# A change to a kernel

A Trainium2 kernel in raw Bass. Each change is traced through the code before it is run; then its result is given, and at the end why.

## The inputs

The reference program's inputs, by name, type and shape:

~~~text
x: float32 [1354, 128]
adj: float32 [1354, 1354]
L0_gnn_W: float32 [128, 128]
L0_gnn_B: float32 [128]
L0_ffn_Wg: float32 [128, 8]
L0_ffn_bg: float32 [8]
L0_ffn_bias: float32 [8]
L0_ffn_W1: float32 [8, 128, 256]
L0_ffn_b1: float32 [8, 256]
L0_ffn_W2: float32 [8, 256, 128]
L0_ffn_b2: float32 [8, 128]
L1_gnn_gat_W: float32 [3, 128, 128]
L1_gnn_gat_a: float32 [3, 256, 1]
L1_gnn_edge_Wih: float32 [384, 128]
L1_gnn_edge_Whh: float32 [384, 128]
L1_gnn_edge_bih: float32 [384]
L1_gnn_edge_bhh: float32 [384]
L1_gnn_node_Wih: float32 [384, 128]
L1_gnn_node_Whh: float32 [384, 128]
L1_gnn_node_bih: float32 [384]
L1_gnn_node_bhh: float32 [384]
L1_ffn_router_w: float32 [8, 128]
L1_ffn_w1: float32 [8, 341, 128]
L1_ffn_w2: float32 [8, 128, 341]
L1_ffn_w3: float32 [8, 341, 128]
~~~

## The kernel

This version passes the check below. Parts that the changes do not touch are left out, as marked.

~~~python
from contextlib import ExitStack
import concourse.bass as bass
from concourse import mybir
F32 = mybir.dt.float32
F32R = mybir.dt.float32r
BF16 = mybir.dt.bfloat16
I32 = mybir.dt.int32
U32 = mybir.dt.uint32
ALU = mybir.AluOpType
ACT = mybir.ActivationFunctionType
AX = mybir.AxisListType
P = 128
N = 1354
T = -(-N // P)
NP = T * P
CW = 512
C = -(-N // CW)
E = 8
H0 = 256
M0 = H0 // P
H1 = 341
HP = -(-H1 // 3)
HT = [(k * HP, min(HP, H1 - k * HP)) for k in range(3)]
WALL = 2 * H1 + len(HT) * P
GROUPS = [(0, 6), (6, T)]
CAP = [b - a for a, b in GROUPS]
BLOCKS = [(2 * (min(N, b * P) - a * P) + E * (P - 1)) // P for a, b in GROUPS]
SPARE = [n - -(-2 * (min(N, b * P) - a * P) // P) for n, (a, b) in zip(BLOCKS, GROUPS)]
TABLE = [E * n + m for n, m in zip(CAP, SPARE)]
BLOCK = [(g, i) for g in range(2) for i in range(BLOCKS[g])]
NB = len(BLOCK)
XRING = 8
AHEAD = 4
YRING = 6
# ... lines 35 to 41 stand in the diff
PARTS = 3
BUCKET = 104.0
BUCKETS = 40
BELOW = 832.0
ABOVE = 16.0
ROUND = 12582912.0
HUGE = 1.0e38
NO_EDGE = -9.0e15
def rows(t):
    return min(P, N - t * P)
def width(c):
    return min(CW, N - c * CW)
def cols(c):
    return slice(c * CW, c * CW + width(c))
def tiles(c):
    return range(c * CW // P, min(T, (c + 1) * CW // P))
def group(t):
    return int(t >= GROUPS[1][0])
def runs(c):
    own = tiles(c)
    cut = [(g, max(a, own[0]), min(b, own[-1] + 1)) for g, (a, b) in enumerate(GROUPS)]
    return [(g, a, b) for g, a, b in cut if a < b]
TILES0 = C * E * M0
LAG0 = 3
RING0 = 6
UNITS_C = -(-T // 2)
UNITS = C * UNITS_C
RINGY = 7
RINGT = 2
def unit(g):
    c, u = divmod(g, UNITS_C)
    return c, 2 * u, min(2, T - 2 * u)
PE0 = {
    1: [("turn", 0), ("v",)], 3: [("unit", 6)], 4: [("unit", 7)], 6: [("unit", 8)], 7: [("unit", 9)], 11: [("unit", 10), ("unit", 11)],
    12: [("mean", 1, 1)], 13: [("var", 1, 1)], 15: [("logits", 1)], 17: [("turn", 1)], 18: [("unit", 12)], 19: [("mean", 2, 0)],
    20: [("var", 2, 0), ("unit", 13)], 22: [("unit", 14)], 23: [("unit", 15)], 24: [("unit", 16), ("unit", 17)], 26: [("mean", 1, 2)],
    28: [("var", 1, 2)], 30: [("logits", 2)], 32: [("htok", 0)], 33: [("turn", 2), ("hw", 0)], 34: [("hw", 1)], 35: [("hw", 2)], 36: [("hw", 3)],
    37: [("mean", 2, 1)], 38: [("var", 2, 1)], 41: [("htok", 1)], 42: [("hw", 4)], 43: [("hw", 5)], 45: [("hw", 6)], 46: [("hw", 7)]}
ACT0 = {
    0: [("sq", 9), ("ln", 9), ("arg", 7), ("exp", 7), ("inv", 9)], 2: [("arg", 8), ("sq", 10), ("ln", 10), ("inv", 10)], 3: [("exp", 8)],
    4: [("arg", 9), ("exp", 9)], 5: [("sq", 11), ("ln", 11), ("inv", 11)], 6: [("sq", 12), ("arg", 10), ("ln", 12), ("exp", 10), ("inv", 12)],
    7: [("arg", 11)], 8: [("exp", 11), ("sq", 13), ("ln", 13), ("inv", 13)], 12: [("center", 1, 1)], 13: [("var", 1, 1)], 14: [("neg", 0)],
    15: [("rank", 1), ("sq", 14), ("ln", 14), ("inv", 14)], 16: [("sq", 15), ("ln", 15), ("inv", 15)], 17: [("arg", 12), ("exp", 12)],
    18: [("sq", 16), ("arg", 13), ("ln", 16), ("exp", 13), ("inv", 16)],
    19: [("center", 2, 0), ("sq", 17), ("arg", 14), ("ln", 17), ("exp", 14), ("inv", 17)], 20: [("arg", 15), ("exp", 15), ("neg", 1)],
    21: [("var", 2, 0), ("arg", 16), ("exp", 16), ("neg", 2)], 22: [("arg", 17), ("exp", 17)], 23: [("neg", 3), ("neg", 4)], 25: [("neg", 5)],
    26: [("neg", 6)], 27: [("center", 1, 2), ("neg", 7)], 28: [("var", 1, 2), ("neg", 8)], 31: [("rank", 2), ("neg", 9)], 32: [("htok", 0)],
    33: [("hw", 0), ("neg", 10)], 34: [("hw", 1)], 35: [("hw", 2)], 36: [("hw", 3)], 37: [("center", 2, 1)], 38: [("var", 2, 1)], 39: [("htok", 1)],
    41: [("hw", 4)], 43: [("hw", 5)], 45: [("hw", 6)], 46: [("hw", 7)]}
DVE0 = {
    0: [("sign", 8), ("cut", 7), ("mult", 8)], 1: [("step", 8), ("sign", 9)], 2: [("v",), ("mult", 9)], 3: [("step", 9), ("cut", 8)],
    4: [("sign", 10), ("mult", 10), ("step", 10)], 5: [("cut", 9)], 6: [("sign", 11), ("mult", 11), ("step", 11)], 7: [("cut", 10)],
    8: [("sign", 12), ("mult", 12)], 9: [("cut", 11), ("step", 12)], 10: [("sign", 13), ("mult", 13)],
    11: [("x1", 1), ("center", 1, 1), ("step", 13)], 13: [("scale", 1, 1)], 15: [("rank", 1), ("sign", 14), ("turn", 1)],
    16: [("cut", 12), ("mult", 14)], 17: [("cut", 13), ("x2", 0)], 18: [("step", 14), ("sign", 15)],
    19: [("center", 2, 0), ("mult", 15), ("step", 15), ("sign", 16)], 20: [("mult", 16), ("cut", 14), ("step", 16)],
    21: [("cut", 15), ("sign", 17), ("mult", 17)], 22: [("scale", 2, 0), ("step", 17), ("cut", 16)], 23: [("diag", 0), ("cut", 17)],
    25: [("x1", 2), ("center", 1, 2), ("diag", 1)], 26: [("diag", 2)], 27: [("diag", 3), ("diag", 4), ("diag", 5)], 28: [("scale", 1, 2)],
    29: [("diag", 6), ("diag", 7)], 30: [("rank", 2), ("diag", 8), ("turn", 2)], 31: [("diag", 9), ("diag", 10)], 32: [("mask", 0)],
    33: [("x2", 1), ("mask", 1)], 34: [("mask", 2)], 35: [("mask", 3)], 36: [("mask", 4)], 37: [("center", 2, 1)], 38: [("scale", 2, 1)],
    39: [("mask", 5)], 40: [("split", 0), ("mask", 6), ("mask", 7)], 42: [("mask", 8)], 43: [("mask", 9)], 46: [("split", 1)], 47: [("mask", 10)]}
LN_ORDER = [(1, 0)]
LN_ORDER += [x[1:] for q in range(C * E * M0) for x in PE0.get(q, []) if x[0] == "mean"]
LN_ORDER += [(2, C - 1)] + [(3, c) for c in range(C)]
LN_AT = {key: n for n, key in enumerate(LN_ORDER)}
MAIN_PE = {
    (0, 0): [("spread", 3)], (0, 1): [("spread", 4)], (0, 2): [("spread", 5)], (0, 3): [("turned", 1)], (0, 4): [("spread", 6), ("gates", 0, 1)],
    (0, 5): [("spread", 7)], (0, 6): [("spread", 8)], (0, 7): [("turned", 2)], (0, 9): [("mid", 0, 1)], (1, 7): [("gates", 0, 2)],
    (1, 10): [("mid", 0, 2)], (2, 1): [("turned", 3)], (2, 9): [("turned", 4)], (2, 10): [("turned", 5), ("gates", 1, 0)], (3, 3): [("mid", 1, 0)],
    (3, 10): [("turned", 6)], (4, 0): [("turned", 7)], (4, 4): [("turned", 8), ("mean", 3, 0)], (4, 7): [("var", 3, 0)], (4, 10): [("logits", 3)],
    (5, 1): [("ztok", 0)], (5, 3): [("prefix", 0)], (6, 0): [("gates", 1, 1)], (6, 2): [("mid", 1, 1)], (6, 8): [("mean", 3, 1)],
    (7, 0): [("var", 3, 1)], (7, 4): [("logits", 4)], (7, 5): [("ztok", 1)], (7, 7): [("prefix", 1)]}
MAIN_DVE = {
    (0, 0): [("blend", 0, 0)], (0, 4): [("add", 0, 0)], (1, 0): [("mid", 0, 1)], (1, 4): [("blend", 0, 1)], (1, 6): [("add", 0, 1)],
    (1, 7): [("top", 1)], (2, 0): [("share", 1)], (2, 1): [("rest", 1, 0)], (2, 2): [("rest", 1, 1)], (2, 4): [("mid", 0, 2)],
    (2, 6): [("blend", 0, 2)], (2, 7): [("add", 0, 2)], (2, 10): [("top", 2)], (3, 3): [("share", 2)], (3, 4): [("rest", 2, 0)],
    (3, 8): [("mid", 1, 0)], (3, 10): [("rest", 2, 1)], (4, 1): [("blend", 1, 0)], (4, 4): [("add", 1, 0)], (4, 8): [("center", 3, 0)],
    (5, 0): [("scale", 3, 0)], (5, 3): [("scores", 3), ("ranks", 3), ("picks", 3)], (5, 5): [("weights", 3)], (5, 7): [("slots", 3)],
    (6, 5): [("mid", 1, 1)], (6, 7): [("blend", 1, 1)], (6, 9): [("add", 1, 1)], (7, 1): [("center", 3, 1)], (7, 5): [("scale", 3, 1)],
    (7, 8): [("scores", 4), ("ranks", 4), ("picks", 4)], (7, 10): [("weights", 4)], (8, 1): [("slots", 4)], (8, 3): [("starts", 0)], (8, 6): [("list", 0)]}
MAIN_ACT = [
    ("spread", 3), ("spread", 4), ("spread", 5), ("turned", 1), ("spread", 6), ("spread", 7), ("gates", 0, 1), ("spread", 8), ("new", 0, 1),
    ("turned", 2), ("gates", 0, 2), ("factor", 1), ("part", 1, 0), ("part", 1, 1), ("part", 1, 2), ("turned", 3), ("new", 0, 2), ("turned", 4),
    ("factor", 2), ("support", 0), ("gates", 1, 0), ("part", 2, 0), ("turned", 5), ("part", 2, 1), ("new", 1, 0), ("part", 2, 2), ("table",),
    ("turned", 6), ("turned", 7), ("turned", 8), ("center", 3, 0), ("var", 3, 0), ("rank", 3), ("ztok", 0), ("support", 1), ("table", "tanh"),
    ("gates", 1, 1), ("new", 1, 1), ("table",), ("center", 3, 1), ("var", 3, 1), ("rank", 4), ("ztok", 1)]
PRE_ACT = [("support", 2), ("gates", 1, 2)]
PRE_DVE = [("mid_r", 1, 2)]
PE1A = {0: [("mid", 1, 2)], 6: [("logits", 5)]}
PE1B = {2: [("mean", 3, 2)], 3: [("var", 3, 2)], 6: [("ztok", 2)], 8: [("prefix", 2)], 10: [("xtok", 0)], 11: [("xtok", 1)], 12: [("xtok", 2)]}
ACT1A = {0: [("new", 1, 2)], 4: [("table",)], 7: [("table", "tanh")]}
ACT1B = {2: [("center", 3, 2)], 4: [("var", 3, 2), ("table", "silu")], 7: [("rank", 5), ("table", "silu"), ("ztok", 2)],
         10: [("xtok", 0)], 11: [("xtok", 1)], 12: [("xtok", 2)]}
DVE1A = {0: [("mid_n", 1, 2)], 1: [("blend", 1, 2), ("add", 1, 2)]}
DVE1B = {2: [("center", 3, 2)], 4: [("scale", 3, 2)], 6: [("scores", 5), ("ranks", 5), ("picks", 5)], 7: [("weights", 5)], 8: [("slots", 5)],
         9: [("starts", 1)], 10: [("list", 1)]}
DVE1B.setdefault(FETCH - AHEAD + 3, []).append(("combine", 0, 0))
ALONE = 3
CONSTS1 = 12
PARTS1 = [(GROUPS[1][0], 8), (8, T)]
SENDS = {6: [(t, j) for t in tiles(C - 1) for j in range(2)]}
def pair(b):
    return b % 2 if b >= ALONE else 0
def build(nc, xT_d, adjT_d, W_d, B_d, Wg_d, bg_d, bias_d, W1_d, b1_d, W2_d, b2_d,
          gW_d, gWT_d, ga_d, eWih_d, eWhh_d, ebih_d, ebhh_d, nWih_d, nWhh_d, nbih_d, nbhh_d,
          rw_d, w1_d, w3_d, w2_d, out_d, xg0_d, xg1_d, yg0_d, yg1_d):
    with ExitStack() as ctx:
        def sb(name, shape, dt=F32):
            return ctx.enter_context(nc.sbuf_tensor(name, shape, dt))
        def sem(name):
            return ctx.enter_context(nc.semaphore(name))
        def place(slot, bytes_, variants):
            out = []
            for variant in variants:
                used = 0
                with ExitStack() as inner:
                    for name, shape, dt in variant:
                        tensor = inner.enter_context(nc.sbuf_tensor(name, shape, dt))
                        if not name.startswith("pad"):
                            out.append(tensor)
                        n = 2 if dt == BF16 else 4
                        for d in shape[1:]:
                            n *= d
                        used += n
                assert used <= bytes_, (slot, used, bytes_)
            sb(slot, [P, bytes_ // 4])
            return out
        xT = sb("xT", [P, N])
        zT = sb("zT", [P, NP])
        gruw = sb("gruw", [P, 2, 3 * P])
        (regL, regLr) = place("slotL", 6 * CW * 4, [
            [("regL", [P, 6 * CW], F32)],
            [("regLr", [P, 6 * CW], F32R)],
        ])
        regR = sb("regR", [P, 1030])
        ident = sb("ident", [P, P])
        sel6 = sb("sel6", [P, 6])
        sel16f = sb("sel16f", [P, E])
        sel16 = sb("sel16", [P, E], F32R)
        tri = sb("tri", [P, E, E])
        one = sb("one", [P, 1])
        zero = sb("zero", [P, 1])
        meanw = sb("meanw", [P, 1])
        eps = sb("eps", [P, 1])
        above = sb("above", [P, 1])
        tiny = sb("tiny", [P, 1])
        rowW = sb("rowW", [1, P])
        cmat = sb("cmat", [P, P])
        gate_bias = sb("gate_bias", [P, 2, E])
        rstd = sb("rstd", [P, 3, T])
        gru_b = sb("gru_b", [P, 2, 2, 3])
        gru_c = sb("gru_c", [P, 2, 4])
        b1c = sb("b1c", [P, E * M0])
        ga = sb("ga", [P, 2 * K])
        u18 = sb("u18", [P, T, 2, 18], BF16)
        dcol = sb("dcol", [P, T])
        rt = sb("rt", [P, 4, 4 * E])
        g16 = sb("g16", [P, 4, 16], F32R)
        rs = sb("rs", [P, 2, 4])
        negsum = sb("negsum", [P, T])
        negtot = sb("negtot", [P, 1])
        flag = sb("flag", [1, 2], I32)
        gen = sb("gen", [P, 1])
        rw = sb("rw", [P, E])
        identb = sb("identb", [P, P], BF16)
        sel6b = sb("sel6b", [P, 6], BF16)
        bucket_no = sb("bucket_no", [P, BUCKETS])
        bucket_col = sb("bucket_col", [P, 3])
        (adjT, x3tok, picked_y, answer) = place("slotA", T * N * 4, [
            [("adjT", [P, T, N], F32)],
            [("x3tok", [P, T, P], F32), ("picked_y", [P, 2, T, P], F32), ("answer", [P, T, P], F32)],
        ])
        (y_units, msg, zhi, zlo, masks, wc, s_sum, wall, rowx, before, oneb, slot) = place("slotB", 43648, [
            [("y_units", [P, RINGY, 2, CW], F32), ("msg", [P, T, P], F32), ("zhi", [P, 2, CW], F32R), ("zlo", [P, 2, CW], F32R)],
            [("masks", [P, T, N], BF16), ("wc", [P, T, PARTS, K * BUCKETS], BF16), ("s_sum", [P, T, K * BUCKETS], F32)],
            [("wall", [P, E, WALL], F32), ("rowx", [P, OWN, 2, XW], F32), ("before", [P, P], BF16), ("oneb", [P, 2], BF16), ("slot", [P, T, 2], U32)],
        ])
        (W1hi, W1lo, W2s, hr_ring, GT0, Wl0, Wg, wcat, gWT, b2x, b2hi, b2lo, nsT, ge, pr_ring, xblk, xturned, hbuf, hturned, mk, ecap, bno, cmp, shares1,
         place1, t1, floor1, chosen, spot, place_no, red1, row_no, wall_at, unused, goes) = place("slotC", 46144, [
            [("W1hi", [P, E, H0], F32R), ("W1lo", [P, E, H0], F32R), ("W2s", [P, E, M0, P], F32),
             ("hr_ring", [P, RING0, CW], F32), ("GT0", [P, 2, CW], F32R), ("Wl0", [P, P], F32), ("Wg", [P, E], F32),
             ("wcat", [P, 3 * P + 6], F32), ("gWT", [P, K, P], F32), ("b2x", [P, P], F32), ("b2hi", [P, P], F32R),
             ("b2lo", [P, P], F32R)],
            [("nsT", [P, N], F32), ("ge", [P, 4, CW], F32), ("pr_ring", [P, 7, CW], F32), ("xblk", [P, XRING, XW], F32),
# ... lines 226 to 314 left out
        names = """x_in adjT_in0 adjT_in1 adjT_in2 adjT_first0 adjT_first1 adjT_first2 wts0_in gate_in W1_in ffn0_in gat_in gru_in
            out_done const_raw const_set zpad_set pad_zero sel16_set wc0_ps wc0_set center_ps square_set rows_ps rows_act rows_dve
            tables_in tables_const picked pos_ps pos_read weighed slot_set list_set xtok_ps xtok_set sent0 sent1
# ... lines 318 to 342 left out
        def _(sp):
# ... lines 344 to 383 left out
            for g in range(2):
                n = TABLE[g] * XW
# ... lines 386 to 403 left out
                    sp.wait_ge(s["list_set"], g + 1)
                    sp.wait_ge(s[f"sent{g}"], 32 * (GROUPS[g][1] - GROUPS[g][0]))
                at(sp, "xt_ps", b - AHEAD + 1)
                at(sp, "y_set", b - XRING + 1)
                row = sp.value_load(row_no[0:1, b:b + 1], min_val=0, max_val=(TABLE[g] - 1) * P)
                sp.dma_start(xblk[:, b % XRING, :], xg_d[g][bass.ds(row, P), :]).then_inc(s[f"xb_in{b % AHEAD}"], 16)
            for b in range(NB):
                block_load(b)
                if b == FETCH:
                    for i in range(YRING):
                        sp.wait_ge(s[f"y_out{i}"], 16 * len(range(i, BLOCKS[0], YRING)))
                    for j in range(2):
                        sp.dma_start(*fetched(0, j)).then_inc(s["got0"], 16)
            full = GROUPS[0][1]
            sp.wait_ge(s["answered"], 1)
            sp.dma_start(out_d[0:full * P, :].rearrange("(t p) d -> p t d", p=P), answer[:, 0:full, :]).then_inc(s["out_done"], 16)
            for i in range(YRING):
                sp.wait_ge(s[f"y_out{i}"], 16 * len(range(i, NB, YRING)))
            sp.dma_start(*fetched(1, 0)).then_inc(s["got0"], 16)
            half = PARTS1[0][1]
            sp.wait_ge(s["answered"], 2)
            sp.dma_start(out_d[full * P:half * P, :].rearrange("(t p) d -> p t d", p=P), answer[:, full:half, :]).then_inc(s["out_done"], 16)
            sp.wait_ge(s["answered"], 3)
            sp.dma_start(out_d[half * P:(T - 1) * P, :].rearrange("(t p) d -> p t d", p=P), answer[:, half:T - 1, :]).then_inc(s["out_done"], 16)
            sp.dma_start(out_d[(T - 1) * P:N, :], answer[0:rows(T - 1), T - 1, :]).then_inc(s["out_done"], 16)
            sp.wait_ge(s["out_done"], 64)
        @block.gpsimd
        def _(pool):
            pool.memset(zeros[:, :], 0.0).then_inc(s["zpad_set"], 1)
            raw = [(ident[:, :], 0.0), (sel6[:, :], 0.0), (sel16f[:, :], 0.0), (tri[:, :, :], 1.0), (one[:, :], 1.0), (zero[:, :], 0.0),
                   (meanw[:, :], 1.0 / P), (eps[:, :], 1.0e-5), (above[:, :], ABOVE), (tiny[:, :], 1.0e-19)]
            for ap, value in raw:
                pool.memset(ap, value).then_inc(s["const_raw"], 1)
            pool.iota(bucket_no[:, :], pattern=[[1, BUCKETS]], base=1, channel_multiplier=0,
                      allow_small_or_imprecise_dtypes=True).then_inc(s["const_raw"], 1)
            pool.iota(bucket_col[:, 0:1], pattern=[[1, 1]], base=1, channel_multiplier=1,
                      allow_small_or_imprecise_dtypes=True).then_inc(s["const_raw"], 1)
            pool.memset(zT[:, N:NP], 0.0).then_inc(s["zpad_set"], 1)
            pool.memset(squares[:, N:NP], 0.0).then_inc(s["zpad_set"], 1)
            pool.wait_ge(s["const_raw"], len(raw) + 2)
            pool.affine_select(out=ident[:, :], in_=ident[:, :], compare_op=ALU.not_equal, fill=1.0,
                               base=0, pattern=[[-1, P]], channel_multiplier=1).then_inc(s["const_set"], 1)
            pool.wait_ge(s["const_set"], 1)
            pool.tensor_scalar(cmat[:, :], ident[:, :], 1.0 / P, None, ALU.subtract).then_inc(s["zpad_set"], 1)
            pool.affine_select(out=tri[:, :, :], in_=tri[:, :, :], compare_op=ALU.is_gt, fill=0.0,
                               base=0, pattern=[[1, E], [-1, E]], channel_multiplier=0).then_inc(s["const_set"], 1)
            n = 2
            for ap, k, parts in ((sel16f, E, 2), (sel6, 6, PARTS)):
                for part in range(parts):
                    pool.affine_select(out=ap[:, :], in_=ap[:, :], compare_op=ALU.not_equal, fill=1.0, base=-k * part,
                                       pattern=[[-1, k]], channel_multiplier=1).then_inc(s["const_set"], 1)
                    n += 1
                    pool.wait_ge(s["const_set"], n)
            pool.tensor_copy(identb[:, :], ident[:, :]).then_inc(s["const_set"], 1)
            pool.tensor_scalar(bucket_col[:, 1:2], bucket_col[:, 0:1], BUCKETS + 0.5, float(BUCKETS), ALU.is_gt, ALU.mult).then_inc(s["bins_set"], 1)
            pool.tensor_scalar(bucket_col[:, 2:3], bucket_col[:, 0:1], 2 * BUCKETS + 0.5, float(BUCKETS), ALU.is_gt, ALU.mult).then_inc(s["bins_set"], 1)
            pool.wait_ge(s["bins_set"], 2)
            pool.tensor_tensor(bucket_col[:, 1:2], bucket_col[:, 1:2], bucket_col[:, 2:3], ALU.add).then_inc(s["bins_set"], 1)
            pool.wait_ge(s["bins_set"], 3)
            pool.tensor_tensor(bucket_col[:, 0:1], bucket_col[:, 1:2], bucket_col[:, 0:1], ALU.subtract).then_inc(s["bins_set"], 1)
            pool.tensor_copy(sel6b[:, :], sel6[:, :]).then_inc(s["const_set"], 1)
            pool.memset(b2x[:, :], 0.0).then_inc(s["pad_zero"], 1)
            pool.tensor_copy(GT0[:, :, :].rearrange("p i n -> p (i n)"), zero[:, 0:1].to_broadcast([P, 2 * CW])).then_inc(s["pad_zero"], 1)
            pool.wait_ge(s["w_ready"], UNITS)
            for t in range(T):
                r = rows(t)
                blk = adjT[0:r, t, t * P:t * P + r]
                pool.wait_ge(s["dcol_set"], t + 1)
                pool.wait_ge(s["neg_acc"], t + 1)
                pool.affine_select(out=blk, in_=blk, compare_op=ALU.not_equal, fill=0.0, base=0, pattern=[[-1, r]],
                                   channel_multiplier=1).then_inc(s["offdiag_set"], 1)
            pool.wait_ge(s["b_free"], 1)
            pool.memset(before[:, :], 1.0).then_inc(s["tables_const"], 1)
            pool.memset(oneb[:, :], 1.0).then_inc(s["tables_const"], 1)
            for g in range(2):
                pool.iota(ecap[:, GROUPS[g][0]:GROUPS[g][1], :], pattern=[[0, CAP[g]], [CAP[g] * P, E]], base=0, channel_multiplier=0,
                          allow_small_or_imprecise_dtypes=True).then_inc(s["tables_const"], 1)
            for i, step in enumerate((1, P)):
                pool.iota(bno[:, i, :], pattern=[[step, max(BLOCKS)]], base=0, channel_multiplier=0,
                          allow_small_or_imprecise_dtypes=True).then_inc(s["tables_const"], 1)
            pool.wait_ge(s["tables_const"], 6)
            pool.affine_select(out=before[:, :], in_=before[:, :], compare_op=ALU.is_gt, fill=0.0, base=0, pattern=[[1, P]],
                               channel_multiplier=-1).then_inc(s["tables_const"], 1)
            pool.iota(rowx[:, :, :, P:P + 1].rearrange("p t j o -> p t (j o)"), pattern=[[P, OWN], [IDS, 2]], base=FIRST, channel_multiplier=1,
                      allow_small_or_imprecise_dtypes=True).then_inc(s["tables_const"], 1)
            pool.iota(unused[:, :], pattern=[[P, YRING]], base=0, channel_multiplier=1, allow_small_or_imprecise_dtypes=True).then_inc(s["tables_const"], 1)
            def send(t, j):
                c = t // 4
                g = group(t)
                a = GROUPS[g][0]
                if t % 4 == 0 and j == 0:
                    pool.wait_ge(s["slot_set"], c + 1)
                    pool.wait_ge(s["weighed"], c + 1)
                    pool.wait_ge(s["htok_set"], C + c + 1)
                r = rows(t)
                pool.indirect_dma_start(xg_d[g], bass.IndirectOffsetOnAxis(slot[0:r, t, j:j + 1], 0), rowx[0:r, t - a, j, :], None
                                        ).then_inc(s[f"sent{g}"], 16)
            def block_sent(b):
                g = BLOCK[b][0]
                pool.wait_ge(s["y_set"], b + 1)
                pool.indirect_dma_start(yg_d[g], bass.IndirectOffsetOnAxis(goes[:, b % YRING:b % YRING + 1], 0), yblk[:, b % YRING, :], None
                                        ).then_inc(s[f"y_out{b % YRING}"], 16)
            for i in range(2):
                pool.memset(place_no[:, :, i, :], float(i)).then_inc(s["tables_const"], 1)
            pool.tensor_scalar(floor1[:, :, :], tri[:, :, :], -1.0e-37, None, ALU.mult).then_inc(s["tables_const"], 1)
            pool.wait_ge(s["tables_const"], CONSTS1)
            pool.wait_ge(s["tables_in"], 64)
            for t in range(8):
                for j in range(2):
                    send(t, j)
            for b in range(NB):
                block_sent(b)
                for t, j in SENDS.get(b, []):
                    send(t, j)
        CONSTS = 2 + 2 + PARTS + 2
        @block.scalar
        def _(act):
            def ln_square(l, c):
                n = LN_AT[l, c]
                xc, y, _ = ln_buffers(l, c)
                at(act, "ln_xc", n + 1)
                at(act, "ln_z", n - 1)
                nc.scalar.activation(y, xc, ACT.Square).then_inc(s["ln_sq"], 1)
            def ln_rsqrt(l, c):
                n, w = LN_AT[l, c], width(c)
                _, y, v = ln_buffers(l, c)
                at(act, "ln_var", n + 1)
                nc.scalar.activation(v, ln_bank(l, c)[:, 0:w], ACT.Ln, bias=eps[:, 0:1]).then_inc(s["ln_log"], 1)
                at(act, "ln_log", n + 1)
                nc.scalar.activation(y, v, ACT.Exp, scale=-0.5).then_inc(s["ln_y0"], 1)
                at(act, "ln_y0", n + 1)
                nc.scalar.activation(v, y, ACT.Square).then_inc(s["ln_y2"], 1)
            def rec_square(g):
                c, a, _ = unit(g)
                if c:
                    at(act, f"adjT_in{c}", 32)
                elif a < 6:
                    at(act, f"adjT_first{a // 2}", 16)
                else:
                    at(act, "adjT_in0", 32)
                at(act, "gnn_mm", g - RINGY + 1)
                nc.scalar.activation(unit_y(g), unit_adj(g), ACT.Square).then_inc(s["rec_sq"], 1)
            def rec_log(g):
                act.wait_ge(s["rec_sq"], g + 1)
                nc.scalar.activation(unit_y(g), unit_y(g), ACT.Ln, bias=tiny[0:unit_rows(g), 0:1]).then_inc(s["rec_log"], 1)
            def rec_first(g):
                act.wait_ge(s["rec_log"], g + 1)
                nc.scalar.activation(unit_y(g), unit_y(g), ACT.Exp, scale=-0.5).then_inc(s["rec_set"], 1)
            def argument(g):
                at(act, "newton_y", g + 1)
                nc.scalar.activation(unit_y(g), unit_y(g), ACT.Square, bias=one[0:unit_rows(g), 0:1]).then_inc(s["sens_arg"], 1)
            def sensitivity(g):
                at(act, "sens_arg", g + 1)
                nc.scalar.activation(unit_y(g), unit_y(g), ACT.Exp, scale=-2.0).then_inc(s["sens_exp"], 1)
            def h_tokens(c):
                at(act, "htok_ps", c + 1)
                if c == 0:
                    act.wait_ge(s["tables_in"], 64)
                k = len(tiles(c))
                nc.scalar.copy(hTok[:, c * 4:c * 4 + k, :], B_SIDE[:, 0:k * P]).then_inc(s["htok_set"], 1)
            def head_products(t):
                at(act, "hw_ps", t + 1)
                if t == 0:
                    at(act, "W1_lo", 2)
                    at(act, "newton_y", UNITS)
                nc.scalar.copy(hW[:, t, :], B_SIDE[:, 0:K * P]).then_inc(s["hw_set"], 1)
# ... lines 570 to 733 left out
            def tokens(c, name, n):
# ... lines 735 to 739 left out
                else:
                    act.wait_ge(s["tables_const"], CONSTS1)
                    at(act, "sent0", 32 * min(c * 4, GROUPS[0][1]))
                    for g, a, b in runs(c):
                        first = GROUPS[g][0]
                        ins = nc.scalar.copy(rowx[:, a - first:b - first, :, 0:P], read[:, a - c * 4:b - c * 4, :].unsqueeze(2).to_broadcast([P, b - a, 2, P]))
# ... lines 746 to 829 left out
        def _(pe):
# ... lines 831 to 1188 left out
            def prefix(c):
                at(pe, "tables_const", CONSTS1)
# ... lines 1191 to 1303 left out
        def _(dve):
# ... lines 1305 to 1374 left out
            def route_ranks(n):
                l, k, L, D, X, G, m1, m2 = route_views(n)
                g4 = [rank[:, i, 0:k * E * E].rearrange("p (t e f) -> p t e f", t=k, e=E) for i in range(2)]
                if l:
                    at(dve, "tables_const", CONSTS1)
# ... lines 1380 to 1391 left out
            def route_gates(n):
                l, k, L, D, X, G, m1, m2 = route_views(n)
                if l:
# ... lines 1395 to 1397 left out
                    at(dve, "tables_const", CONSTS1)
# ... lines 1399 to 1407 left out
                    for g, lo, hi in runs(n - C):
                        first = GROUPS[g][0]
                        ins = nc.vector.tensor_tensor(rowx[:, lo - first:hi - first, :, P + 1], p2[:, lo - a:hi - a, :],
# ... lines 1411 to 1428 left out
            def route_slots(n):
# ... lines 1430 to 1433 left out
                at(dve, "tables_const", CONSTS1)
# ... lines 1435 to 1933 left out
def kernel(**inputs):
# ... lines 1935 to 1976 left out
    for name, n, d in (("xg0", TABLE[0] * P, XW), ("xg1", TABLE[1] * P, XW), ("yg0", FIRST + 2 * IDS, P), ("yg1", FIRST + 2 * IDS, P)):
# ... lines 1978 to 1981 left out
~~~

## The check

Each version is built for the chip and then run in the instruction-level simulator with its race detector on. The run must end, and the outputs must be finite and agree with the reference within bounds. A version can fail by a data race, a semaphore race, a deadlock, NaN or inf, wrong values, a read of memory that it has not written, or a refusal by the build. The simulator fills memory that was never written with NaN and refuses most reads of bytes that still belong to an earlier tile.

## Change 1, to the kernel above

~~~diff
--- before.py
+++ after.py
@@ -35,7 +35,7 @@
 OWN = max(b - a for a, b in GROUPS)
 IDS = OWN * P
 FIRST = YRING * P
-XW = P + 2
+XW = P + 16
 FETCH = BLOCKS[0] + 10
 K = 3
 SIGN = -(1 << 31)
~~~

### Trace

1. The diff has one hunk with one line: `XW = P + 2` becomes `XW = P + 16`, so 130 becomes 144. XW appears in `rowx` (slotB), `xblk` (slotC), the zero fill's `n = TABLE[g] * XW` and the DRAM tables `xg0` and `xg1`. No semaphore, wait, queue or PSUM bank is named.

2. Numbers: T = 11, GROUPS = (0,6) and (6,11), so OWN = 6. BLOCKS = (1536+1016)//128 = 19 and (1172+1016)//128 = 17. SPARE = 7 and 7, so TABLE = 55 and 47. n goes from 7150 to 7920 for group 0 and from 6110 to 6768 for group 1.

3. Does slotB still hold its third variant? WALL = 682 + 384 = 1066, so `wall` takes 8·1066·4 = 34112 B. `rowx` takes 6·2·144·4 = 6912 (was 6240), `before` 256, `oneb` 4, `slot` 88. The sum is 41372 against 43648. It fits, with the assert in `place` closing the question.

4. Does slotC hold `xblk`? It grows from 8·130·4 = 4160 to 4608, or 448 B more. The first variant adds up to 46136 of 46144, so that variant explains the slot size. In the second, `nsT` 5416, `ge` 8192, `pr_ring` 14336 and `xblk` 4608 make 32552; the remaining members are left out, and no total can be formed. The slot size itself is a literal, so no tensor outside the slot moves.

5. Members after `xblk` move up 448 B. Could one land on live bytes of the first variant? Formerly they began at about 32100, inside `hr_ring` (24576 to 36864), and ran on over later members. The printed pool writers, such as `ecap` and `bno`, follow `pool.wait_ge(s["b_free"], 1)`. That wait does not name slotC, and its increment is left out; the printed lines show no newly live byte.

6. Indices. `rowx[:, :, :, P:P + 1]` receives ids, `[..., P + 1]` receives weights, `[..., 0:P]` receives tokens. All are relative to P, not XW. The iota pattern `[[P, OWN], [IDS, 2]]` counts values, not addresses. In `block_load`, `xblk[:, b % XRING, :]` and `xg_d[g][bass.ds(row, P), :]` are both [128, 144]. The last row is at most (TABLE − 1)·128, so the access ends within TABLE·128 rows.

7. The scatter `rowx[0:r, t - a, j, :]` now sends 144 columns. Who writes columns 130 to 143? No printed line does. Does the DMA therefore read never-written memory? The bytes run from 34112 to 41024 of slotB. The earlier variants cover them: `msg` 28672 to 34304, `zhi` 34304 to 38400, `zlo` 38400 to 42496; then `wc` about 29788 to 37708 and `s_sum` about 37708 to 42988. These are tensors of the layers that run before `b_free`, though their full-width writes are left out. The bytes then hold old values, not the NaN fill. Bytes of finite bf16 pairs read as fp32 stay finite, and the DMA only copies.

8. Is that read ordered with the old writers? The pool queue waits for `b_free` before anything in `rowx`, and `send` comes later on the same queue. The later overwrite by `tokens` waits `at(act, "sent0", 32 * min(c * 4, GROUPS[0][1]))`, which covers columns it writes; the extra columns get no writer at all. No new race is seen.

9. Do the junk columns reach arithmetic? The transposing readers of `xblk` are left out. The useful columns are 0 to 129, and the table keeps the same positions. A reader that took `xblk[:, i, :]` whole would have taken id and weight as features before the change, so a P-based slice is likely.

10. Zero fill: is `zeros` wide enough for 7920? Its definition and the DMA lines are left out. `h_tokens` waits `tables_in` 64 before writing `hTok`, so the fill is four DMAs, and `zeros` plausibly lies there. Its width cannot be settled from the print. The completion count depends on the number of DMAs, and the visible waits for 64 are untouched.

11. DMA shape: a row of 576 B is above the 512 B that the Trainium skill gives as the minimum for line rate (DMA page), and the per-engine descriptor count is far below 65,535. `indirect_dma_start` stays on gpsimd, as required.

12. Weighing: every printed use follows XW. The riskiest new access is the scatter of columns 130 to 143, stale but earlier written, ordered by `pool.wait_ge(s["b_free"], 1)`. The remaining doubts are the strictness of the read check on those bytes, then the unseen width of `zeros` and total of slotC. The forecast is a narrow pass, with an unwritten or foreign-byte read as the chief alternative.

Verdict before the run: it passes the check (chance of passing: 54 in 100).

### Result

The version read memory that it had not written, or went out of bounds.

~~~text
RuntimeError: Attempt to read data for sbuf tensor rowx (id: 59) accessed memory that's potentially conflicting with
  - wc (line 159, 
~~~

## Trying a fix

The message names `rowx` as the tensor read and `wc` as the other holder of bytes; it is cut after "line 159". Step 7 saw the stale columns but took old finite values as enough. In slotB `rowx` starts at 34112, and `wc` spans about 29788 to 37708. Columns 130 to 143 of its first row are bytes 34632 to 34688, still those of `wc`. The printed writers fill `0:P`, column `P` and column `P + 1`, which was the whole row while XW was 130. `XW = P + 16` makes `rowx[0:r, t - a, j, :]` in `send` read 14 columns without a writer. A repair that keeps the whole-row scatter must write them after `b_free` and before the first `send`. The pool queue holds both points, so one memset there serves both groups, and its completion can enter `CONSTS1`. Narrowing the scatter instead would need a strided table destination.

~~~diff
--- before.py
+++ after.py
@@ -138,5 +138,5 @@
 DVE1B.setdefault(FETCH - AHEAD + 3, []).append(("combine", 0, 0))
 ALONE = 3
-CONSTS1 = 12
+CONSTS1 = 13
 PARTS1 = [(GROUPS[1][0], 8), (8, T)]
 SENDS = {6: [(t, j) for t in tiles(C - 1) for j in range(2)]}
@@ -507,4 +507,5 @@
                 pool.memset(place_no[:, :, i, :], float(i)).then_inc(s["tables_const"], 1)
             pool.tensor_scalar(floor1[:, :, :], tri[:, :, :], -1.0e-37, None, ALU.mult).then_inc(s["tables_const"], 1)
+            pool.memset(rowx[:, :, :, P + 2:XW], 0.0).then_inc(s["tables_const"], 1)
             pool.wait_ge(s["tables_const"], CONSTS1)
             pool.wait_ge(s["tables_in"], 64)
~~~

The memset gives columns 130 to 143 an owner, and `pool.wait_ge(s["tables_const"], CONSTS1)` orders it before every scatter. The printed increments add up to 12, so the new one makes 13, and the wait for 6 still precedes it. Later writers touch other columns. The remaining risks are a left-out wait with a literal count and a left-out reader of `xblk` tied to the old width. The build already fits, so a pass is likely. Chance of passing: 86 in 100.

The patched version passed the check.

The run confirms that the memset gives columns 130 to 143 a writer before the first `send`, and that no second fault shows; the patched version was not run on a chip. It cures the read and keeps the wider rows. `CONSTS1 = 13` also holds the printed PE, ACT and DVE waits on `tables_const` for the memset, although the pool's own wait already guards the sends, so it adds some order. The remark that a narrower scatter would need a strided table destination was not tried.

## Why change 1 failed

The deciding rule is the check's own: it refuses most reads of bytes that still belong to an earlier tile, whatever they hold. With `XW = P + 2` the tokens, the ids and the weights together wrote the whole row, so each byte that `send` read had been taken over from the earlier variants of slotB.

On a chip, likely only the checker objects: the DMA would copy stale bytes into columns 130 to 143 of the tables, away from the useful ones. The readers of `xblk` are not printed, and this is not run.

The trace in hindsight. Step 7 went wrong. It asked the right question, found that "No printed line does" write columns 130 to 143, and even placed `wc` over those bytes. It then closed on "The bytes then hold old values, not the NaN fill". That answers only half of the check, which also "refuses most reads of bytes that still belong to an earlier tile". Finite contents and a DMA that "only copies" are no defence.

Step 8 asks only about races, and its finding stands; but order after `b_free` does not give the bytes a new writer. Step 12 named the strictness of the read check as a doubt, though the printed check states it.

The counts and byte sums in steps 2 to 5 recount correctly. The doubts about the width of `zeros` and the slotC total did not turn into faults: the patched version keeps `XW = P + 16` and passes.

To carry over. When a row is widened and any instruction or DMA reads the whole row, list the writer of every new column; in memory shared with an earlier tensor, this check refuses most reads of bytes that still belong to that tensor, however finite they are.
